# A change to a kernel

A Trainium2 kernel in raw Bass for eight cores. Each change is traced through the code before it is run; then its result is given, and at the end why.

## The inputs

From the reference program:

~~~python
kernel_name = 'mk_conv_seq_d4_conv_nchw512_r4_8c0bff'
~~~

The reference program's inputs, by name, type and shape, before any split over the cores:

~~~text
x: float32 [16, 128, 16, 16]
L0_conv_lpu_w: float32 [128, 1, 3, 3]
L0_conv_qkv_w: float32 [384, 128]
L0_conv_out_w: float32 [128, 128]
L0_conv_cpb_w1: float32 [128, 2]
L0_conv_cpb_w2: float32 [16, 128]
L0_conv_logits_scale: float32 [16, 1, 1]
L0_conv_gamma1: float32 [128]
L0_conv_beta1: float32 [128]
L0_conv_gamma2: float32 [128]
L0_conv_beta2: float32 [128]
L0_conv_pw1_w: float32 [512, 128]
L0_conv_dw_w: float32 [512, 1, 3, 3]
L0_conv_pw2_w: float32 [128, 512]
L0_conv_sr_scale: float32 []
L0_conv_sr_bias: float32 []
L0_conv_rs1: float32 [128]
L0_conv_rs2: float32 [128]
L1_conv_w1s: float32 [32, 128, 1, 1]
L1_conv_w1a: float32 [32, 32, 1, 1]
L1_conv_w2s: float32 [32, 32, 3, 3]
L1_conv_w2a: float32 [32, 32, 3, 3]
L1_conv_w3s: float32 [128, 32, 1, 1]
L1_conv_w3a: float32 [128, 128, 1, 1]
L1_conv_g1: float32 [32]
L1_conv_b1: float32 [32]
L1_conv_m1: float32 [32]
L1_conv_v1: float32 [32]
L1_conv_g2: float32 [32]
L1_conv_b2: float32 [32]
L1_conv_m2: float32 [32]
L1_conv_v2: float32 [32]
L1_conv_g3: float32 [128]
L1_conv_b3: float32 [128]
L1_conv_m3: float32 [128]
L1_conv_v3: float32 [128]
L2_conv_q1_w: float32 [64, 128]
L2_conv_q1_b: float32 [64]
L2_conv_bn1_g: float32 [64]
L2_conv_bn1_b: float32 [64]
L2_conv_bn1_m: float32 [64]
L2_conv_bn1_v: float32 [64]
L2_conv_q2_w: float32 [32, 64]
L2_conv_q2_b: float32 [32]
L2_conv_bn2_g: float32 [32]
L2_conv_bn2_b: float32 [32]
L2_conv_bn2_m: float32 [32]
L2_conv_bn2_v: float32 [32]
L2_conv_p1_w: float32 [64, 64]
L2_conv_p1_b: float32 [64]
L2_conv_fus_w: float32 [128, 128, 3, 3]
L2_conv_fus_b: float32 [128]
L2_conv_bn3_g: float32 [128]
L2_conv_bn3_b: float32 [128]
L2_conv_bn3_m: float32 [128]
L2_conv_bn3_v: float32 [128]
L2_conv_gamma: float32 [1]
L3_conv_Wq: float32 [128, 128]
L3_conv_bq: float32 [128]
L3_conv_Wk: float32 [128, 128]
L3_conv_bk: float32 [128]
L3_conv_Wv: float32 [128, 128]
L3_conv_bv: float32 [128]
L3_conv_Wo: float32 [128, 128]
L3_conv_bo: float32 [128]
~~~

## The kernel

This version passes the check below. Parts that the changes do not touch are left out, as marked.

~~~python
import math
from contextlib import ExitStack
import numpy as np
import concourse.bass as bass
from concourse import mybir
F32 = mybir.dt.float32
BF16 = mybir.dt.bfloat16
I32 = mybir.dt.int32
ALU = mybir.AluOpType
ACT = mybir.ActivationFunctionType
AX = mybir.AxisListType
CORES = 8
IMAGES, C, H, W = 16, 128, 16, 16
B = IMAGES // CORES
PX = H * W
NPX = B * PX
PH, PW = H + 2, W + 2
TAPS, CENTRE = 9, 4
NH, HD = 16, 8
WS, SHIFT = 8, 4
WT = WS * WS
HG = 4
RG = NH // HG
PAIR = 2 * WT
HID = 4 * C
HC = HID // C
DENSE, DEPTH = ((0, 1), (0, 1)), ((2, 3), (2, 3))
SPARSE = [0]
for depth in DEPTH:
# ... lines 30 to 35 stand in the diff
CPB = SIDE ** 2
P1 = 32
GR = 4
OS = P1 // GR
C2, C4 = C // 2, C // 4
TXW = C2 + C + C4
EW = C + C4
KX = 3
LN_EPS, BN_EPS, NORM_MIN = 8e-8, 1e-5, 1e-12
ROOT2 = float(np.float32(math.sqrt(2.0)))
PAR = ["lpu"] * TAPS + ["g1", "b1", "g2", "b2", "rs1", "rs2", "srs", "srb", "ls"] \
    + ["v"] * 6 + ["g"] * 6 + ["m"] * 6 + ["b"] * 6 + ["cb"] * 6 + ["p1b", "gamma", "bq", "bk", "bo", "bv"]
COL = {name: PAR.index(name) for name in PAR}
BNS = 6
RAWW = P1 + KX * P1 + C
ACT_OS = (1, 4, 6)
ACT_OUT = {o for i, o in enumerate(P1 * j + k for k in range(P1) for j in range(GR)) if i * 13 % 32 < 13}
PACKS = {
    "early": [("par", len(PAR)), ("ident", C), ("cw2", NH)],
    "attn": [("wqkv", 3 * C), ("same_head", C), ("headmask", HG), ("raw", RAWW)],
    "ffn": [("wo", C), ("pw1", HID), ("dwc", HC * TAPS), ("pw2", HC * C)],
    "adder": [("w1a", OS), ("w2a", TAPS * OS), ("w3a", C), ("sel8", OS * P1), ("sel32", 2 * P1 - 1), ("half8", P1), ("half32", C), ("fold", C)],
    "late": [("q1", C2), ("fus", TAPS * C), ("l3", 4 * C)],
}
WIDTH = {pack: sum(n for _, n in parts) for pack, parts in PACKS.items()}
INPUTS = {"x": (B, C, PX), "cpb": (2, C + CPB), "mask": (C - WT, 2 * PAIR + NH * WT), "dw": (len(DENSE[0]) * TAPS * C,), "narrow": (C2, KX * C4 + C2), **{p: (C, n) for p, n in WIDTH.items()}}
class Chain:
    def __init__(self, eng, sem):
        self.eng, self.sem, self.n = eng, sem, 0
    def mark(self, ins):
        self.n += 1
        ins.then_inc(self.sem, 1)
        return self.n
    def wait(self, n=None):
        self.eng.wait_ge(self.sem, self.n if n is None else n)
# ... lines 71 to 73 left out
def build(nc, dram, out):
    ctx = ExitStack()
    with ctx:
        def sb(name, shape, dt=F32):
            return ctx.enter_context(nc.sbuf_tensor(name, shape, dt))
        def sem(name):
            return ctx.enter_context(nc.semaphore(name))
        tiles = {p: sb(f"{p}_pack", [C, n]) for p, n in WIDTH.items()}
        part = {}
        for p, parts in PACKS.items():
            at = 0
            for name, n in parts:
# ... lines 86 to 93 left out
        sel8 = part["sel8"].rearrange("p (s o) -> p s o", s=OS)
        q1, l3 = part["q1"], part["l3"]
        fus = part["fus"].rearrange("p (t o) -> p t o", t=TAPS)
# ... lines 97 to 99 left out
        ffw = sb("ffw", [C, len(DENSE[0]), TAPS, C])
        narrow = sb("narrow", [C2, KX * C4 + C2])
        q2, p1 = narrow[:, 0:KX * C4], narrow[:, KX * C4:KX * C4 + C2]
        diag = sb("diag", [C, TAPS, C])
# ... lines 104 to 112 left out
        n1a, n2a, n3a = sb("n1a", [C, OS]), sb("n2a", [C, TAPS * OS]), sb("n3a", [C, C])
        w2_sum, half_w1, half_w2, half_w3 = sb("w2_sum", [C, OS]), sb("half_w1", [C, P1]), sb("half_w2", [C, P1]), sb("half_w3", [C, C])
# ... lines 115 to 118 left out
        lscale, eps_bn, eps_ln, one, y_bias, q_bias, o_bias, junk, mean_w = (small[:, 30 + i:31 + i] for i in range(9))
# ... lines 120 to 137 left out
        products = sb("products", [C, B, TAPS, H, W])
# ... lines 139 to 142 left out
        parts = sb("parts", [C, B, PX])
# ... lines 144 to 151 left out
        py1 = sb("py1", [C2 + 1, B, PX])
        mix = sb("mix", [C2 + 1, C2 + C4])
# ... lines 154 to 156 left out
        e_out = sb("e_out", [C2, B, EW])
# ... lines 158 to 160 left out
        x5 = sb("x5", [C, B, PX])
        q_s, k_s, vw = qn, kn, xw
        low3, sum4, rec4 = sb("low3", [C, B, 2]), sb("sum4", [C, B, 2]), sb("rec4", [C, B, 2])
        pix, pix_t = (t[:].rearrange("p b (h n) -> p b h n", h=2) for t in (qk_sq, qk_raw))
        result = sb("result", [C, B, PX])
        PB = ctx.enter_context(nc.psum_tensor("PB", [C, 8, NPX], F32))
        early_in, cpb_in, attn_in, ffn_in, adder_in, late_in, narrow_in, tab_out, pos_in, mask_in, stored = (
            sem(n) for n in ("early_in", "cpb_in", "attn_in", "ffn_in", "adder_in", "late_in", "narrow_in", "tab_out", "pos_in", "mask_in", "stored"))
        dw_in = [sem(f"dw_in{m}") for m in DENSE[0]]
        x_in = [sem(f"x_in{b}") for b in range(B)]
        dve_own, act_own, pool_own = sem("dve_own"), sem("act_own"), sem("pool_own")
        zeroed, ls_dve, diag_dve, diag_act, gate_pe, gate_dve, tab_pe, tab_act, ident_pool, sd_act, halves_dve, pw2_act, pw2m_act, ffw_pool, b2_pe, b2_act, \
            wvo_pe, wvo_act, maskl_pool, zeros_pool = (sem(n) for n in (
                "zeroed", "ls_dve", "diag_dve", "diag_act", "gate_pe", "gate_dve", "tab_pe", "tab_act", "ident_pool", "sd_act", "halves_dve", "pw2_act", "pw2m_act",
                "ffw_pool", "b2_pe", "b2_act", "wvo_pe", "wvo_act", "maskl_pool", "zeros_pool"))
        ls_act, t3_act, xw_pool, raw2_dve, wide_pool, x4p_pool, py2_pool = (sem(n) for n in ("ls_act", "t3_act", "xw_pool", "raw2_dve", "wide_pool", "x4p_pool", "py2_pool"))
        pad_act, lpu_pe, x1_act, x1_dve, selt_pe, qk_pe, qk_dve, v_pe, sq_act, nrm_pe, nrm_act, rnorm_dve, rnorm_pe, kn_dve, qbd_dve, qn_dve, qbd_act, vbd_act, score_pe, top_dve, sub_pe, exp_act, \
            prob_dve, pv_pe, ot_act, ot_dve, mean_dve, proj_pe = (sem(n) for n in (
                "pad_act", "lpu_pe", "x1_act", "x1_dve", "selt_pe", "qk_pe", "qk_dve", "v_pe", "sq_act", "nrm_pe", "nrm_act", "rnorm_dve", "rnorm_pe", "kn_dve", "qbd_dve", "qn_dve", "qbd_act", "vbd_act", "score_pe",
                "top_dve", "sub_pe", "exp_act", "prob_dve", "pv_pe", "ot_act", "ot_dve", "mean_dve", "proj_pe"))
        lsq_act, var_pe, sd1_act, res_act, x2_dve, hid_pe, hid_act, dense_pe, sums_dve, h2_act, h2_dve, y_pe = (sem(n) for n in (
# ... lines 182 to 189 stand in the diff
            attn_dve, gw_pe, gw_act, fus_pe, x5_act = (sem(n) for n in (
                "q1_pe", "py1_act", "fold_pe", "mix_dve", "q2_pe", "py2_act", "turn_pe", "tx_dve", "mixed_pe", "mixed_dve", "mixed_act", "energy_pe", "eout_dve",
                "eout_act", "fine_pe", "low_dve", "exp2_act", "attn_dve", "gw_pe", "gw_act", "fus_pe", "x5_act"))
        qk3_pe, vw_pe, q3_act, k3_dve, vw_dve, score3_pe, low3_dve, exp3_act, pix_dve, turn3_pe, pt_act, pt_dve, out3_pe, res_dve = (sem(n) for n in (
            "qk3_pe", "vw_pe", "q3_act", "k3_dve", "vw_dve", "score3_pe", "low3_dve", "exp3_act", "pix_dve", "turn3_pe", "pt_act", "pt_dve", "out3_pe", "res_dve"))
        def col(name, k=0, n=C):
            return par[0:n, COL[name] + k:COL[name] + k + 1]
        def bn(ap, k, lo=0, hi=C):
            return ap[lo:hi, k:k + 1]
        def inside(t, b):
            return t[:, b, 1:1 + H, 1:1 + W]
        def shifted(t, b, tap):
            return t[:, b, tap // KX:tap // KX + H, tap % KX:tap % KX + W]
        def rows(ap):
            return ap.rearrange("p (y x) -> p y x", y=H)
        def window_pair(b, p):
            base = x1[:, b, :]
            return bass.AP(base.tensor, base.offset + p * WS * W + SHIFT, [list(base.ap[0]), [WS, 2], [W, WS], [1, WS]])
        def bank(b, k):
            return PB[:, 4 * b + k]
        def by_head(b, p):
            return PB[:, 4 * b:4 * b + 4, 256 * p:256 * p + 256]
        def mixed(b):
            return PB[:, 4 * b + 3, 0:2 * (C2 + C4)].rearrange("p (h n) -> p h n", h=2)
        def energy(b):
            return PB[0:C2, 4 * b + 3, PX:PX + EW]
        def fine(b):
            return PB[:, 4 * b + 3, NPX - C4:NPX]
        taps = [CENTRE] + [t for t in range(TAPS) if t != CENTRE]
        DIAG_ACT = (1, 3, 5, 7)
        units = [(1, b, os) for b in range(B) for os in range(OS)] + [(2, t, os) for t in range(TAPS) for os in range(OS)] \
            + [(3, 0, P1 * j + k) for k in range(P1) for j in range(GR)]
        VECTOR, SCALAR = range(2)
        def engine(layer, u):
            return SCALAR if (u in ACT_OUT if layer == 3 else u in ACT_OS) else VECTOR
        count = [0, 0]
        numbered = []
        for unit in units:
            e = engine(unit[0], unit[2])
            numbered.append((*unit, e, count[e]))
            count[e] += 1
        def layer_units(layer, e, b=None):
            return [(tap, u, i) for l, tap, u, on, i in numbered if l == layer and on == e and (b is None or tap == b)]
        def spread_table(eng, y):
            return eng.dma_start(posraw[y * WS:y * WS + WS, :].rearrange("p (h n) -> p h n", h=NH), postab[:, :, (WS - 1 - y) * WS:(WS - 1 - y) * WS + WT])
        def summed(eng, layer, b=B - 1):
            for e, used in ((VECTOR, used_dve), (SCALAR, used_act)):
                eng.wait_ge(used, 1 + max(i for l, tap, _, on, i in numbered if on == e and l == layer and (l > 1 or tap == b)))
# ... lines 238 to 261 left out
        def _(pool):
            own = Chain(pool, pool_own)
            pool.memset(zeros[:, :], 0.0).then_inc(zeros_pool, 1)
            pool.memset(xp[:], 0.0).then_inc(zeroed, 1)
            for cell, value in ((eps_bn, BN_EPS), (eps_ln, LN_EPS), (one, 1.0), (junk, 1.0)):
                pool.memset(cell, value).then_inc(zeroed, 1)
            pool.memset(mean_w, 1.0 / C).then_inc(zeroed, 1)
            pool.wait_ge(early_in, 16)
            pool.tensor_copy(ident_b[:, :], ident).then_inc(ident_pool, 1)
            pool.tensor_scalar(bias_keys[0:WT].rearrange("k p (w i) -> k (p w) i", w=2), ident[0:WT, 0:WT].unsqueeze(1).to_broadcast([WT, 4, WT]), 16.0, None, ALU.mult).then_inc(ident_pool, 1)
            pool.wait_ge(gate_dve, 1)
            pool.memset(vbd[:], 0.0).then_inc(zeroed, 1)
            for b in range(B):
                if b == 0:
                    pool.wait_ge(x1_act, 2)
                else:
                    pool.wait_ge(x1_dve, 1)
                for p in range(2):
                    pool.tensor_copy(xw[:, b, p].rearrange("p (w y x) -> p w y x", w=2, y=WS), window_pair(b, p)).then_inc(xw_pool, 1)
            pool.wait_ge(attn_in, 16)
            pool.wait_ge(ls_act, 1)
# ... lines 283 to 288 stand in the diff
            def fuse(m):
                pool.tensor_tensor(ffw[:, m], ffw[:, m], pw1[:, C * m:C * m + C].unsqueeze(1).to_broadcast([C, TAPS, C]), ALU.mult).then_inc(ffw_pool, 1)
            centre(0)
            pool.wait_ge(ffn_in, 16)
            pool.wait_ge(score_pe, 1)
            fuse(0)
            centre(1)
            pool.wait_ge(sums_dve, 1)
            fuse(1)
            pool.wait_ge(raw2_dve, 1)
            pool.tensor_copy(shift1[:, :].rearrange("p (g o) -> p g o", g=GR), raw2[:, 0:P1].unsqueeze(1).to_broadcast([C, GR, P1])).then_inc(wide_pool, 1)
            for g in range(GR):
                pool.tensor_copy(shift2[:, :, P1 * g:P1 * g + P1], raw2[0:KX * P1, P1:P1 + KX * P1].rearrange("p (t o) -> p t o", t=KX)).then_inc(wide_pool, 1)
            pool.tensor_scalar(q_bias, col("bq"), float(C) ** -0.5, None, ALU.mult).then_inc(ffw_pool, 1)
            for b in range(B):
                pool.wait_ge(x4_act, b + 1)
                pool.tensor_copy(inside(x4p, b), rows(x4[:, b])).then_inc(x4p_pool, 1)
            pool.wait_ge(x4p_pool, B)
            for b in range(B):
                pool.wait_ge(py2_act, b + 1)
                for k in range(KX):
                    if b + k:
                        pool.wait_ge(py2_pool, KX * b + k)
                    lo, at = C4 * k, 2 + PW + 1 - k
                    dst = py2[lo:lo + C4, b, at:at + H * PW].rearrange("p (y x) -> p y x", x=PW)[:, :, 0:W]
                    pool.tensor_copy(dst, rows(py2_row[lo:lo + C4, b])).then_inc(py2_pool, 1)
        @block.scalar
        def _(act):
# ... lines 317 to 325 left out
            act.wait_ge(zeroed, 1)
            act.copy(inside(xp, 0), rows(x_raw[:, 0])).then_inc(pad_act, 1)
            act.wait_ge(tab_pe, 1)
            got = PB[0:NH, 3, 0:CPB]
            shifts = bass.AP(got.tensor, got.offset, [list(got.ap[0]), [1, WS], [SIDE, SIDE], [1, WS]])
            act.activation(tabs[:, :].rearrange("h (k r x) -> h k r x", k=WS, x=WS)[:, ::-1], shifts, ACT.Sigmoid).then_inc(tab_act, 1)
            act.wait_ge(zeroed, 6)
            act.activation(bn_sd, par[:, COL["v"]:COL["v"] + BNS], ACT.Sqrt, bias=eps_bn).then_inc(sd_act, 1)
            act.wait_ge(lpu_pe, 1)
            act.copy(x1[:, 0, 0:PX], PB[:, 0, 0:PX]).then_inc(x1_act, 1)
            act.copy(x1[:, 0, PX:PX + SHIFT], PB[:, 0, 0:SHIFT]).then_inc(x1_act, 1)
# ... lines 337 to 348 left out
            def values(b):
                for p in range(2):
                    base = vbd[:, 2 * b + p]
                    dst = bass.AP(base.tensor, base.offset, [list(base.ap[0]), [HG * P1, RG], [P1 + HD, HG], [1, HD]])
                    act.copy(dst, PB[:, 6, PX * b + C * p:PX * b + C * p + C].rearrange("k (r h d) -> k r h d", r=RG, h=HG)).then_inc(vbd_act, 1)
            def exps(b):
                for r in range(RG):
                    act.wait_ge(sub_pe, RG * b + r + 1)
                    act.activation(prob[:, b, r].rearrange("k p h i -> k (p h i)"), bank(b, r), ACT.Exp).then_inc(exp_act, 1)
            def residual(b):
                act.activation(res[:, b], x1[:, b, 0:PX], ACT.Identity, bias=col("b1"), scale=col("rs1")).then_inc(res_act, 1)
            def reorder(eng, b, half):
                dst = ot[:, b, (1 - half) * C:(1 - half) * C + C].rearrange("c (i p t) -> c p i t", i=4, p=2)
                return eng(dst, bank(b, 1 + half)[:, 0:C].rearrange("c (p i t) -> c p i t", p=2, i=4))
            act.wait_ge(zeroed, 7)
# ... lines 364 to 385 left out
            act.copy(y_bias, bank(0, 0)[:, NPX - 1:NPX]).then_inc(b2_act, 1)
            act.wait_ge(pv_pe, 2)
            reorder(act.copy, 0, 0).then_inc(ot_act, 1)
            act.activation(junk, junk, ACT.Sqrt)
            def norm1(b):
                act.wait_ge(proj_pe, b + 1)
                act.activation(ln_sq[:, b], bank(b, 3)[:, 0:PX], ACT.Square).then_inc(lsq_act, 1)
                act.wait_ge(var_pe, b + 1)
                act.activation(ln_r[:, b], bank(b, 0)[:, 0:2], ACT.Sqrt, bias=eps_ln).then_inc(sd1_act, 1)
                act.activation(normed[:, b], bank(b, 3)[:, 0:PX], ACT.Copy, scale=col("g1")).then_inc(lnt1_act, 1)
            def hidden(b):
                act.wait_ge(zeroed, 9)
                for i, m in enumerate(DEPTH[b]):
                    act.wait_ge(hid_pe, SPARSE[b] + i + 1)
                    act.copy(inside(hid, SPARSE[b] + i), rows(bank(b, m)[:, 0:PX])).then_inc(hid_act, 1)
# ... lines 401 to 403 left out
            def squared_relu(b, m):
                act.wait_ge(dense_pe, sum(len(d) for d in DENSE[0:b]) + m + 1)
                own.link(act.activation(h2[:, m, b], bank(b, m)[:, 0:PX], ACT.Relu))
                act.activation(h2[:, m, b], h2[:, m, b], ACT.Square).then_inc(h2_act, 1)
            def norm2(b):
                act.wait_ge(y_pe, b + 1)
                act.activation(ln_sq[:, b], bank(b, 2)[:, 0:PX], ACT.Square, bias=y_bias).then_inc(ysq_act, 1)
                act.wait_ge(yvar_pe, b + 1)
                act.activation(ln_r[:, b], bank(b, 1)[:, 0:2], ACT.Sqrt, bias=eps_ln).then_inc(ysd_act, 1)
                act.activation(normed[:, b], bank(b, 2)[:, 0:PX], ACT.Identity, bias=y_bias).then_inc(lnt2_act, 1)
            norm1(0)
            act.wait_ge(pv_pe, 4)
            reorder(act.copy, 1, 0).then_inc(ot_act, 1)
# ... lines 417 to 425 left out
            squared_relu(1, 0)
            def distance(src, bias, i):
                if i >= ACT_SLOTS:
                    act.wait_ge(used_act, i - ACT_SLOTS + 1)
                slot = act_slot[:, i % ACT_SLOTS]
                slot = slot.rearrange("p (b y x) -> p b y x", b=B, y=H) if len(src.shape) == 4 else slot
                slot = slot.rearrange("p (b n) -> p b n", b=B) if len(src.shape) == 3 else slot
                act.activation(slot[:, 0:PX] if len(src.shape) == 2 else slot, src, ACT.Abs, bias=bias, scale=0.5).then_inc(unit_act, 1)
            def first_units(b):
                for _, os, i in layer_units(1, SCALAR, b):
                    distance(t1[:, PX * b:PX * b + PX], n1a[:, os:os + 1], i)
            def first_relu(b):
                act.wait_ge(fold1_pe, b + 1)
                act.activation(a1x[:, b, 1:1 + H], rows(PB[0:KX * P1, 4 * b + 1, 0:PX]), ACT.Relu, bias=bn(bn_bias, 0, 0, KX * P1),
                               scale=bn(bn_nscale, 0, 0, KX * P1)).then_inc(a1_act, 1)
            act.wait_ge(zeroed, 11)
            act.wait_ge(c1_pe, 1)
            act.copy(t1[:, 0:PX], bank(0, 0)[:, 0:PX]).then_inc(t1_act, 1)
            act.wait_ge(halves_dve, 1)
            act.wait_ge(t1_act, 1)
# ... lines 446 to 451 stand in the diff
            act.wait_ge(c2_pe, 1)
            act.copy(inside(t2p, 0), rows(bank(0, 2)[:, 0:PX])).then_inc(t2_act, 1)
            first_relu(1)
            act.wait_ge(wvo_pe, 1)
            act.copy(wvo[:, :], PB[:, 7, 0:C]).then_inc(wvo_act, 1)
            act.activation(o_bias, PB[:, 7, C:C + 1], ACT.Identity, bias=col("bo")).then_inc(wvo_act, 1)
            act.wait_ge(t2_act, 1)
            act.wait_ge(t2_dve, 1)
            for tap, os, i in layer_units(2, SCALAR):
                distance(t2p[:, :, tap // KX:tap // KX + H, tap % KX:tap % KX + W], n2a[:, tap * OS + os:tap * OS + os + 1], i)
            act.activation(junk, junk, ACT.Exp)
            for b in range(B):
                act.wait_ge(fold2_pe, b + 1)
                act.activation(a2[:, b], PB[0:P1, 5 + b, 0:PX], ACT.Relu, bias=bn(bn_bias, 1, 0, P1), scale=bn(bn_nscale, 1, 0, P1)).then_inc(a2_act, 1)
            act.wait_ge(c3_pe, 1)
            act.copy(t3[:, 0:PX], PB[:, 0, 0:PX]).then_inc(t3_act, 1)
            act.wait_ge(t3_dve, 1)
            for _, o, i in layer_units(3, SCALAR):
                distance(PB[:, 0:B, 0:PX], n3a[:, o:o + 1], i)
            for b in range(B):
                act.wait_ge(sum3_dve, b + 1)
                act.activation(x4[:, b], sum3[:, b], ACT.Relu, bias=bn(bn_bias, 2)).then_inc(x4_act, 1)
            for b in range(B):
                act.wait_ge(q1_pe, b + 1)
                act.activation(py1[0:C2, b], PB[0:C2, 4 * b, 0:PX], ACT.Relu, bias=bn(bn_bias, 3, 0, C2), scale=bn(bn_scale, 3, 0, C2)).then_inc(py1_act, 1)
            act.wait_ge(mixed_pe, 2)
            act.copy(tx[:, 1, :, 0:C2], mixed(1)[:, :, 0:C2]).then_inc(mixed_act, 1)
            act.activation(tx[:, 1, :, C2 + C:TXW], mixed(1)[:, :, C2:C2 + C4], ACT.Relu).then_inc(mixed_act, 1)
            for b in range(B):
                act.wait_ge(q2_pe, b + 1)
                act.activation(py2_row[:, b], PB[0:KX * C4, 4 * b, PX:2 * PX], ACT.Relu, bias=bn(bn_bias, 4, 0, KX * C4), scale=bn(bn_scale, 4, 0, KX * C4)).then_inc(py2_act, 1)
            act.wait_ge(energy_pe, 2)
            act.activation(e_out[:, 1], energy(1), ACT.Identity, bias=col("p1b", 0, C2)).then_inc(eout_act, 1)
            for b in range(B):
                act.wait_ge(low_dve, b + 1)
                act.activation(attn[:, b], fine(b), ACT.Exp, bias=low[:, b:b + 1], scale=-1.0, accum_out=esum[:, b:b + 1]).then_inc(exp2_act, 1)
            for b in range(B):
                act.wait_ge(gw_pe, b + 1)
                act.copy(gw[:, b], PB[0:KX * C4, 4 * b + 1, 0:KX * C]).then_inc(gw_act, 1)
            for b in range(B):
# ... lines 492 to 500 left out
            for b in range(B):
                act.wait_ge(turn3_pe, b + 1)
                act.copy(pix_t[:, b, 0], PB[:, 4 * b + 3, 0:PX]).then_inc(pt_act, 1)
        @block.vector
        def _(dve):
# ... lines 506 to 509 left out
            for t in range(TAPS):
# ... lines 511 to 515 left out
            dve.wait_ge(zeroed, 1)
# ... lines 517 to 520 left out
            for k, t in enumerate(taps):
                tap = shifted(xp, 1, t)
                own.link(dve.scalar_tensor_tensor(acc, tap, col("lpu", t), acc if k else tap, ALU.mult, ALU.add))
# ... lines 524 to 534 left out
            def normalise(b):
                dve.wait_ge(rnorm_pe, 1)
                dve.wait_ge(qk_dve, b + 1)
                for k, (to, done) in enumerate(((qn, qn_dve), (kn, kn_dve))):
# ... lines 539 to 563 left out
            def halves():
                dve.wait_ge(adder_in, 16)
                own.mark(dve.tensor_scalar(n1a[:, :], w1a, -0.5, None, ALU.mult))
                own.link(dve.tensor_tensor(half_w1[:, :].rearrange("p (g s) -> p g s", g=GR), half8.rearrange("p (g s) -> p g s", g=GR),
                                           w1a.unsqueeze(1).to_broadcast([C, GR, OS]), ALU.mult))
                dve.sem_inc(halves_dve, 1)
            def halves_second():
                own.mark(dve.tensor_scalar(n2a[:, :], w2a, -0.5, None, ALU.mult))
                own.link(dve.tensor_reduce(w2_sum[:, :], w2a.rearrange("p (t s) -> p s t", t=TAPS), AX.X, ALU.add))
                dve.tensor_tensor(half_w2[:, :].rearrange("p (g s) -> p g s", g=GR), half8.rearrange("p (g s) -> p g s", g=GR),
                                  w2_sum[:, :].unsqueeze(1).to_broadcast([C, GR, OS]), ALU.mult).then_inc(halves_dve, 1)
# ... lines 575 to 602 left out
            def reorder(b):
                dve.wait_ge(pv_pe, 2 * b + 2)
                dst = ot[:, b, 0:C].rearrange("c (i p t) -> c p i t", i=4, p=2)
                dve.tensor_copy(dst, bank(b, 2)[:, 0:C].rearrange("c (p i t) -> c p i t", p=2, i=4)).then_inc(ot_dve, 1)
# ... lines 607 to 612 left out
            def norm1_end(b):
                dve.wait_ge(rep1_pe, b + 1)
                dve.wait_ge(lnt1_act, b + 1)
                own.link(dve.tensor_tensor(normed[:, b], normed[:, b], bank(b, 0)[:, 0:PX], ALU.mult))
                dve.wait_ge(res_act, b + 1)
                dve.wait_ge(zeroed, 8)
                dve.tensor_tensor(inside(x2p, b), rows(normed[:, b]), rows(res[:, b]), ALU.add).then_inc(x2_dve, 1)
            def depthwise(b, some):
                dve.wait_ge(hid_act, SPARSE[b] + len(DEPTH[b]))
                for k in some:
                    for i, m in enumerate(DEPTH[b]):
                        tap, acc = shifted(hid, SPARSE[b] + i, taps[k]), conv[:, SPARSE[b] + i]
                        if k:
                            own.wait(own.n - len(DEPTH[b]) + 1)
                        own.mark(dve.scalar_tensor_tensor(acc, tap, dwc[:, m, taps[k]:taps[k] + 1], acc if k else tap, ALU.mult, ALU.add))
                if TAPS - 1 in some:
                    own.wait()
                    for i, m in enumerate(DEPTH[b]):
                        acc = conv[:, SPARSE[b] + i]
                        dve.scalar_tensor_tensor(rows(h2[:, m, b]), acc, 0.0, acc, ALU.max, ALU.mult).then_inc(h2_dve, 1)
            def norm2(b):
                dve.wait_ge(ysd_act, b + 1)
                dve.reciprocal(ln_r[:, b], ln_r[:, b]).then_inc(rec2_dve, 1)
            def norm2_end(b):
                dve.wait_ge(rep2_pe, b + 1)
                dve.wait_ge(lnt2_act, b + 1)
                own.link(dve.tensor_tensor(normed[:, b], normed[:, b], bank(b, 1)[:, 0:PX], ALU.mult))
# ... lines 640 to 649 left out
            probabilities(0, range(2))
            row_sums(1)
            reorder(0)
            head_total(1)
            head_reciprocal(1)
            norm1(0)
            probabilities(1, range(0, 1))
            norm1_end(0)
            probabilities(1, range(1, 2))
            reorder(1)
            depthwise(0, range(0, DEPTH_CUTS[0]))
            norm1(1)
            depthwise(0, range(*DEPTH_CUTS))
            norm1_end(1)
            depthwise(0, range(DEPTH_CUTS[1], TAPS))
            depthwise(1, range(0, LATE_CUTS[0]))
            signs()
            halves()
            norm2(0)
            depthwise(1, range(*LATE_CUTS))
            norm2_end(0)
# ... lines 671 to 678 stand in the diff
                dve.tensor_copy(mix[C2:C2 + 1, C2:C2 + C4], PB[C2:C2 + 1, 3, 0:C4]).then_inc(mix_dve, 1)
            def distance(src, w, i):
                if i >= DVE_SLOTS:
                    dve.wait_ge(used_dve, i - DVE_SLOTS + 1)
                slot = dve_slot[:, i % DVE_SLOTS]
                slot = slot.rearrange("p (b y x) -> p b y x", b=B, y=H) if len(src.shape) == 4 else slot
                dve.tensor_scalar(slot[:, 0:PX] if len(src.shape) == 2 and src.shape[-1] == PX else slot, src, w, None, ALU.max).then_inc(unit_dve, 1)
# ... lines 686 to 694 stand in the diff
                dve.memset(a1x[2 * P1:3 * P1, b, 1:1 + H, W - 1:W], 0.0).then_inc(edge_dve, 1)
            dve.wait_ge(zeroed, 11)
# ... lines 697 to 703 stand in the diff
            dve.wait_ge(c1_pe, 2)
            dve.tensor_copy(t1[:, PX:2 * PX], bank(1, 0)[:, 0:PX]).then_inc(t1_dve, 1)
# ... lines 706 to 714 stand in the diff
            dve.wait_ge(t2_act, 1)
            dve.wait_ge(t2_dve, 1)
            for tap, os, i in layer_units(2, VECTOR):
                distance(t2p[:, :, tap // KX:tap // KX + H, tap % KX:tap % KX + W], w2a[:, tap * OS + os:tap * OS + os + 1], i)
            summed(dve, 2)
            for b in range(B):
                dve.tensor_copy(parts[:, b], PB[:, 4, PX * b:PX * b + PX]).then_inc(parts_dve, 1)
            dve.wait_ge(c3_pe, 2)
            dve.tensor_copy(t3[:, PX:2 * PX], PB[:, 1, 0:PX]).then_inc(t3_dve, 1)
            dve.wait_ge(t3_dve, 1)
            dve.wait_ge(t3_act, 1)
            for _, o, i in layer_units(3, VECTOR):
                distance(t3[:, :], w3a[:, o:o + 1], i)
            summed(dve, 3)
            for b in range(B):
                dve.scalar_tensor_tensor(sum3[:, b], PB[:, 3, PX * b:PX * b + PX], bn(bn_nscale, 2), x3[:, b], ALU.mult, ALU.add).then_inc(sum3_dve, 1)
            for b in range(B):
                dve.wait_ge(turn_pe, b + 1)
                dve.tensor_copy(tx[:, b, :, C2:C2 + C], PB[:, 4 * b + 1, 0:2 * C].rearrange("p (h n) -> p h n", h=2)).then_inc(tx_dve, 1)
            dve.wait_ge(mixed_pe, 1)
            dve.tensor_copy(tx[:, 0, :, 0:C2], mixed(0)[:, :, 0:C2]).then_inc(mixed_dve, 1)
            dve.tensor_scalar(tx[:, 0, :, C2 + C:TXW], mixed(0)[:, :, C2:C2 + C4], 0.0, None, ALU.max).then_inc(mixed_dve, 1)
            dve.wait_ge(energy_pe, 1)
            dve.tensor_scalar(e_out[:, 0], energy(0), col("p1b", 0, C2), None, ALU.add).then_inc(eout_dve, 1)
            for b in range(B):
                dve.wait_ge(fine_pe, b + 1)
                dve.tensor_reduce(low[:, b:b + 1], fine(b), AX.X, ALU.min).then_inc(low_dve, 1)
            for b in range(B):
                dve.wait_ge(exp2_act, b + 1)
                own.link(dve.reciprocal(erec[:, b:b + 1], esum[:, b:b + 1]))
# ... lines 745 to 766 left out
        def _(pe):
            mm = pe.matmul
            def keep_warm(k, count, held=False):
                for _ in range(count):
                    mm(PB[:, k], zeros[:, 0:C], zeros[:, :], start=not held, stop=not held, skip_group_check=True)
            pe.wait_ge(zeros_pool, 1)
            keep_warm(0, 9)
            pe.wait_ge(cpb_in, 16)
            mm(PB[:, 7, 0:CPB], cw1, table, start=True, stop=True).then_inc(gate_pe, 1)
            pe.wait_ge(diag_dve, TAPS - len(DIAG_ACT))
            pe.wait_ge(diag_act, len(DIAG_ACT))
            pe.wait_ge(pad_act, 1)
            for k, t in enumerate(taps):
                ins = mm(PB[:, 0, 0:PX], diag[:, t], shifted(xp, 0, t), start=k == 0, stop=k == TAPS - 1)
# ... lines 781 to 820 left out
            def biases(b, r):
                for p in range(2):
                    mm(bank(b, r)[:, 256 * p:256 * p + 256], bias_keys[:, p], posraw[:, 256 * r:256 * r + 256], start=p == 0, stop=False, skip_group_check=True)
            def score(b):
# ... lines 825 to 827 left out
                for p in range(2):
                    for r in range(RG):
                        for half in range(2):
                            lo, at = P1 * r, C * p + WT * half
                            ins = mm(PB[WT * half:WT * half + WT, 4 * b + r, 256 * p:256 * p + 256], kn[lo:lo + P1, b, at:at + WT], qbd[lo:lo + P1, b, :, at:at + WT],
                                     start=False, stop=False, tile_position=(lo, WT * half), skip_group_check=True)
                ins.then_inc(score_pe, 1)
            def less_maximum(b):
                pe.wait_ge(top_dve, 2 * b + 2)
                for r in range(RG):
                    mm(bank(b, r), ident_b[:, :], top[:, b].unsqueeze(2).to_broadcast([PAIR, 2, HG, WT]), start=False, stop=False, skip_group_check=True).then_inc(sub_pe, 1)
# ... lines 839 to 849 left out
            def project(b):
                pe.wait_ge(ot_act, b + 1)
                pe.wait_ge(ot_dve, b + 1)
                for e in range(2):
                    mm(bank(b, 3)[:, C * e:C * e + C], ot[:, b, e::2], wo, start=e == 0, stop=False, skip_group_check=True)
                pe.wait_ge(mean_dve, b + 1)
                for e in range(2):
                    ins = mm(bank(b, 3)[:, C * e:C * e + C], ot_sum[:, b, e:e + 1].to_broadcast([C, C]), wo_mean[:, :], start=False, stop=e == 1, skip_group_check=True)
                ins.then_inc(proj_pe, 1)
            def variance(b, k, ready, done):
                pe.wait_ge(ready, b + 1)
                for h in range(2):
                    ins = mm(bank(b, k)[:, h:h + 1], ln_sq[:, b, C * h:C * h + C], mean_w, start=True, stop=True)
                ins.then_inc(done, 1)
            def spread(b, k, ready, done):
                pe.wait_ge(ready, b + 1)
                for h in range(2):
                    ins = mm(bank(b, k)[:, C * h:C * h + C], ln_r[:, b, h:h + 1].to_broadcast([C, C]), ident, start=True, stop=True)
                ins.then_inc(done, 1)
# ... lines 869 to 887 left out
            keep_warm(3, 8)
            pe.wait_ge(pw2m_act, HC)
            for m in range(HC):
                ins = mm(bank(0, 0)[:, NPX - 1:NPX], pw2m[:, m], col("srb"), start=m == 0, stop=m == HC - 1)
            ins.then_inc(b2_pe, 1)
            keep_warm(3, 4)
            less_maximum(1)
            keep_warm(3, 5)
            attend(0, 0)
            attend(0, 1)
            keep_warm(3, 4)
            project(0)
            keep_warm(1, 3)
            variance(0, 0, lsq_act, var_pe)
            keep_warm(1, 3)
            spread(0, 0, rec1_dve, rep1_pe)
            attend(1, 0)
            def hidden(b):
                pe.wait_ge(x2_dve, b + 1)
                for m in DEPTH[b]:
                    mm(bank(b, m)[:, 0:PX], pw1[:, C * m:C * m + C], inside(x2p, b), start=True, stop=True).then_inc(hid_pe, 1)
            def dense(b, m, some):
                pe.wait_ge(ffw_pool, m + 1)
                for t in some:
                    ins = mm(bank(b, m)[:, 0:PX], ffw[:, m, t], shifted(x2p, b, t), start=t == 0, stop=t == TAPS - 1, skip_group_check=True)
                if TAPS - 1 in some:
                    ins.then_inc(dense_pe, 1)
            def second(b, some):
                pe.wait_ge(hid_act, SPARSE[b + 1])
                for m in some:
                    if m in DENSE[b]:
                        pe.wait_ge(h2_act, sum(len(d) for d in DENSE[0:b]) + m + 1)
                    else:
                        pe.wait_ge(h2_dve, sum(len(d) for d in DEPTH[0:b + 1]))
                    ins = mm(bank(b, 2)[:, 0:PX], pw2c[:, m], h2[:, m, b], start=m == SECOND[0], stop=m == SECOND[-1])
                if SECOND[-1] in some:
                    ins.then_inc(y_pe, 1)
            shift3 = raw2[0:P1, P1 + KX * P1:RAWW]
            ones = one.to_broadcast([C, NPX])
            started = set()
            def add(where, g, sel, src, n=NPX, at=0):
# ... lines 929 to 936 stand in the diff
                        j = u // P1
                        ins = mm(PB[P1 * j:P1 * j + P1, 3], sel32[:, P1 - 1 - u % P1:2 * P1 - 1 - u % P1], slot, start=False, stop=False,
                                 tile_position=(0, P1 * j), skip_group_check=True)
                    elif l == 2:
                        ins = add(4, k % GR, sel8[:, u], slot)
                    else:
                        ins = add(4 * b + 3, k % GR, sel8[:, u], slot[:, 0:PX], PX)
                    ins.then_inc(used_act if on else used_dve, 1)
# ... lines 945 to 957 stand in the diff
                    ins = mm(rows(PB[P1 * dx:P1 * dx + P1, 4 * b + 1, 0:PX])[:, :, at:at + n], fold[:, 0:P1], rows(parts[:, b])[:, :, src:src + n], start=True, stop=True,
                             tile_position=(0, P1 * dx), skip_group_check=True)
                ins.then_inc(fold1_pe, 1)
            def shift_second(b):
                pe.wait_ge(edge_dve, 2 * b + 2)
# ... lines 963 to 970 stand in the diff
            attend(1, 1)
            dense(0, 0, range(1, DENSE_CUTS[0]))
            project(1)
            dense(0, 0, range(*DENSE_CUTS))
            variance(1, 0, lsq_act, var_pe)
            dense(0, 0, range(DENSE_CUTS[1], TAPS))
            spread(1, 0, rec1_dve, rep1_pe)
            dense(0, 1, range(0, HIDDEN_CUT))
            hidden(1)
            dense(0, 1, range(HIDDEN_CUT, TAPS))
            dense(1, 0, range(0, NORM2_CUTS[0]))
            second(0, SECOND)
            dense(1, 0, range(*NORM2_CUTS))
            variance(0, 1, ysq_act, yvar_pe)
            dense(1, 0, range(NORM2_CUTS[1], TAPS))
            spread(0, 1, rec2_dve, rep2_pe)
            dense(1, 1, range(0, SHIFT_CUT))
            pe.wait_ge(wide_pool, 1 + GR)
            shift_first(0)
            dense(1, 1, range(SHIFT_CUT, TAPS))
            pe.wait_ge(b2_act, 1)
# ... lines 992 to 1029 stand in the diff
            mm(PB[:, 3], half_t3[:, :], a2[:].rearrange("p b n -> p (b n)"), start=False, stop=False, skip_group_check=True)
            gather(3)
            pe.wait_ge(narrow_in, 16)
            def own_taps(b, some):
                for t in some:
                    mm(PB[:, 4 * b + 2, 0:PX], fus[:, t], shifted(x4p, b, t), start=t == 0, stop=False, skip_group_check=True)
            for b in range(B):
                pe.wait_ge(x4_act, b + 1)
                mm(PB[0:C2, 4 * b, 0:PX], q1, x4[:, b], start=True, stop=True).then_inc(q1_pe, 1)
            for b in range(B):
                for h in range(2):
                    ins = pe.transpose(PB[:, 4 * b + 1, C * h:C * h + C], x4[:, b, C * h:C * h + C], ident)
                ins.then_inc(turn_pe, 1)
            for b in range(B):
                pe.wait_ge(py1_act, b + 1)
                for h in range(2):
                    ins = mm(mixed(b)[:, h], py1[:, b, C * h:C * h + C], mix[:, :], start=True, stop=True, skip_group_check=True)
                ins.then_inc(mixed_pe, 1)
            for b in range(B):
                mm(PB[0:KX * C4, 4 * b, PX:2 * PX], q2, py1[0:C2, b], start=True, stop=True).then_inc(q2_pe, 1)
            for b in range(B):
                pe.wait_ge(tx_dve, b + 1)
                pe.wait_ge(mixed_dve if b == 0 else mixed_act, 2)
                for h in range(2):
                    ins = mm(energy(b), tx[:, b, h, 0:C2], tx[:, b, h, C2:TXW], start=h == 0, stop=h == 1)
# ... lines 1055 to 1091 left out
            keep_warm(2, 6)
# ... lines 1093 to 1105 left out
def layout(a):
# ... lines 1107 to 1116 left out
    one = lambda v: np.broadcast_to(np.ravel(v), (C,))
# ... lines 1118 to 1120 left out
    cols = list(l0("lpu_w").reshape(C, TAPS).T)
# ... lines 1122 to 1128 left out
    out_of = grp[:, None] * OS + np.arange(OS)[None]
    w1a = l1("w1a").reshape(P1, P1)[out_of, ch[:, None]]
    w2a = l1("w2a").reshape(P1, P1, TAPS)[out_of, ch[:, None]].transpose(0, 2, 1).reshape(C, TAPS * OS)
# ... lines 1132 to 1150 left out
    half8 = np.where((grp[:, None] == outs // OS) & np.array([o % OS not in ACT_OS for o in outs])[None], -0.5, 0.0)
    half32 = np.broadcast_to(np.array([0.0 if o in ACT_OUT else -0.5 for o in range(C)]), (C, C))
    got = {
# ... lines 1154 to 1156 left out
        "wo": l0("out_w").T, "pw1": l0("pw1_w").T, "dwc": l0("dw_w").reshape(HC, C, TAPS).transpose(1, 0, 2).reshape(C, HC * TAPS),
        "pw2": l0("pw2_w").T.reshape(HC, C, C).transpose(1, 0, 2).reshape(C, HC * C),
        "w1a": w1a, "w2a": w2a, "w3a": turned(l1("w3a")), "sel8": (outs[None, None] == out_of[:, :, None]).reshape(C, OS * P1),
        "sel32": np.broadcast_to(np.arange(2 * P1 - 1) == P1 - 1, (C, 2 * P1 - 1)), "half8": half8, "half32": half32, "fold": ch[:, None] == ch[None],
        "q1": l2("q1_w").T, "fus": l2("fus_w").reshape(C, C, TAPS).transpose(1, 2, 0).reshape(C, TAPS * C),
        "l3": np.concatenate([l3("Wq").T, l3("Wk").T, l3("Wv"), l3("Wo").T], 1)}
    packs = {p: np.concatenate([np.asarray(got[n], np.float32) for n, _ in parts], 1) for p, parts in PACKS.items()}
    return {**packs, "mask": np.concatenate([keys.reshape(C - WT, 2 * PAIR), queries.reshape(C - WT, NH * WT)], 1), "cpb": np.concatenate([l0("cpb_w1").T, tab.T], 1), "dw": l0("dw_w").reshape(HC, C, TAPS)[list(DENSE[0])].transpose(0, 2, 1).ravel(),
            "narrow": np.concatenate([np.tile(l2("q2_w").T, (1, KX)), l2("p1_w").T], 1)}
def kernel(**inputs):
# ... lines 1167 to 1175 left out
    r = run(nc, per_core, core_ids=list(range(CORES)))
    return np.concatenate([r.results[c]["out"] for c in range(CORES)], 0).reshape(IMAGES, C, H, W)
~~~

## The check

Each version is built for the chip and then run in the instruction-level simulator with its race detector on. The run must end, and the outputs must be finite and agree with the reference within bounds. A version can fail by a data race, a semaphore race, a deadlock, NaN or inf, wrong values, a read of memory that it has not written, or a refusal by the build. The simulator fills memory that was never written with NaN and refuses most reads of bytes that still belong to an earlier tile. The race detector takes semaphore waits and drains, with what follows from them, as order. Queue order serves between TensorE's matmuls and transposes, except in the row-tile case below; on another engine it does not order a compute instruction's write after an earlier compute instruction's read, whatever the distance. It also counts as data races, when nothing orders them, two engines on one PSUM bank and 32-partition quadrant, reads included; two matmuls from different row tiles of one tiling mode into one bank and quadrant; and two Pool instructions in which different Q7 cores both read or both write the same 16 partitions, the cores being counted from each operand's start partition. A wait on an engine's compute instruction covers its earlier compute instructions. Most reads of SBUF or PSUM bytes last written under another tensor's name are refused, padding included.

## Change 1, to the kernel above

~~~diff
--- before.py
+++ after.py
@@ -30,6 +30,7 @@
     SPARSE.append(SPARSE[-1] + len(depth))
 DENSE_CUTS, HIDDEN_CUT, DEPTH_CUTS = (4, 6), 2, (3, 5)
 NORM2_CUTS, LATE_CUTS, SHIFT_CUT = (4, 7), (6, 8), 5
+AHEAD, SUMS_AHEAD = 4, 5
 SECOND = (0, 2, 3, 1)
 BIASES_FIRST = 3
 SIDE = 2 * WS - 1
@@ -182,8 +183,8 @@
             "lsq_act", "var_pe", "sd1_act", "res_act", "x2_dve", "hid_pe", "hid_act", "dense_pe", "sums_dve", "h2_act", "h2_dve", "y_pe"))
         rec1_dve, rep1_pe, lnt1_act, rec2_dve, rep2_pe, lnt2_act = (sem(n) for n in ("rec1_dve", "rep1_pe", "lnt1_act", "rec2_dve", "rep2_pe", "lnt2_act"))
         ysq_act, yvar_pe, ysd_act, yres_act, x3_dve = (sem(n) for n in ("ysq_act", "yvar_pe", "ysd_act", "yres_act", "x3_dve"))
-        c1_pe, t1_act, t1_dve, parts_dve, fold1_pe, a1_act, edge_dve, c2_pe, t2_act, t2_dve, fold2_pe, a2_act, c3_pe, t3_dve, sum3_dve, x4_act = (
-            sem(n) for n in ("c1_pe", "t1_act", "t1_dve", "parts_dve", "fold1_pe", "a1_act", "edge_dve", "c2_pe", "t2_act", "t2_dve", "fold2_pe", "a2_act",
+        c1_pe, t1_act, t1_dve, parts_dve, parts_act, fold1_pe, a1_act, edge_dve, c2_pe, t2_act, t2_dve, fold2_pe, a2_act, c3_pe, t3_dve, sum3_dve, x4_act = (
+            sem(n) for n in ("c1_pe", "t1_act", "t1_dve", "parts_dve", "parts_act", "fold1_pe", "a1_act", "edge_dve", "c2_pe", "t2_act", "t2_dve", "fold2_pe", "a2_act",
                              "c3_pe", "t3_dve", "sum3_dve", "x4_act"))
         unit_dve, unit_act, used_dve, used_act = (sem(n) for n in ("unit_dve", "unit_act", "used_dve", "used_act"))
         q1_pe, py1_act, fold_pe, mix_dve, q2_pe, py2_act, turn_pe, tx_dve, mixed_pe, mixed_dve, mixed_act, energy_pe, eout_dve, eout_act, fine_pe, low_dve, exp2_act, \
@@ -283,6 +284,10 @@
             pool.tensor_scalar(maskl, headmask, lscale, None, ALU.mult).then_inc(maskl_pool, 1)
             for t in (x2p, hid, a1x, t2p, x4p, py2):
                 pool.memset(t[:], 0.0).then_inc(zeroed, 1)
+            pool.wait_ge(zeroed, 13)
+            pool.memset(py1[C2:C2 + 1], 1.0).then_inc(zeroed, 1)
+            pool.memset(mix[C2:C2 + 1, 0:C2], 0.0).then_inc(zeroed, 1)
+            pool.wait_ge(zeroed, 15)
             def centre(m):
                 pool.wait_ge(dw_in[m], 16)
                 own.link(pool.tensor_scalar(ffw[:, m, CENTRE], ffw[:, m, CENTRE], 1.0, None, ALU.add))
@@ -446,6 +451,8 @@
             first_units(0)
             squared_relu(1, 1)
             norm2(1)
+            summed(act, 1, 0)
+            act.copy(parts[:, 0], bank(0, 3)[:, 0:PX]).then_inc(parts_act, 1)
             first_relu(0)
             act.wait_ge(t1_dve, 1)
             first_units(1)
@@ -671,8 +678,6 @@
             depthwise(1, range(LATE_CUTS[1], TAPS))
             def mixer():
                 dve.wait_ge(narrow_in, 16)
-                dve.memset(py1[C2:C2 + 1], 1.0).then_inc(mix_dve, 1)
-                dve.memset(mix[C2:C2 + 1, 0:C2], 0.0).then_inc(mix_dve, 1)
                 dve.tensor_copy(mix[0:C2, 0:C2], p1).then_inc(mix_dve, 1)
                 dve.wait_ge(fold_pe, 1)
                 dve.tensor_tensor(mix[0:C2, C2:C2 + C4], q2[:, 0:C4], PB[0:C2, 3, 0:C4], ALU.mult).then_inc(mix_dve, 1)
@@ -686,9 +691,6 @@
             def first_units(b):
                 for _, os, i in layer_units(1, VECTOR, b):
                     distance(t1[:, PX * b:PX * b + PX], w1a[:, os:os + 1], i)
-            def first_sums(b):
-                summed(dve, 1, b)
-                dve.tensor_copy(parts[:, b], bank(b, 3)[:, 0:PX]).then_inc(parts_dve, 1)
             def edges(b):
                 dve.wait_ge(a1_act, b + 1)
                 dve.memset(a1x[0:P1, b, 1:1 + H, 0:1], 0.0).then_inc(edge_dve, 1)
@@ -697,7 +699,6 @@
             dve.wait_ge(t1_act, 1)
             first_units(0)
             batch_norms()
-            first_sums(0)
             norm2(1)
             norm2_end(1)
             edges(0)
@@ -706,9 +707,10 @@
             dve.wait_ge(t1_dve, 1)
             first_units(1)
             halves_second()
-            first_sums(1)
+            summed(dve, 1, 1)
+            dve.tensor_copy(parts[:, 1], bank(1, 3)[:, 0:PX]).then_inc(parts_dve, 1)
+            edges(1)
             mixer()
-            edges(1)
             halves_third()
             dve.wait_ge(c2_pe, 2)
             dve.tensor_copy(inside(t2p, 1), rows(bank(1, 2)[:, 0:PX])).then_inc(t2_dve, 1)
@@ -929,8 +931,9 @@
                 lo, first = P1 * g, (where, g) not in started
                 started.add((where, g))
                 return mm(PB[lo:lo + P1, where, at:at + n], sel, src, start=first, stop=False, tile_position=(0, lo), skip_group_check=True)
-            def gather(layer, b=None):
-                for k, (l, tap, u, on, i) in enumerate(v for v in numbered if v[0] == layer and (b is None or v[1] == b)):
+            def gather(layer, b=None, lo=0, hi=None):
+                chosen = [v for v in numbered if v[0] == layer and (b is None or v[1] == b)]
+                for k, (l, tap, u, on, i) in list(enumerate(chosen))[lo:hi]:
                     pe.wait_ge(unit_act if on else unit_dve, i + 1)
                     slot = act_slot[:, i % ACT_SLOTS] if on else dve_slot[:, i % DVE_SLOTS]
                     if l == 3:
@@ -945,13 +948,13 @@
             def shift_first(b):
                 pe.wait_ge(x3_dve, b + 1)
                 mm(bank(b, 0)[:, 0:PX], shift1[:, :], x3[:, b], start=True, stop=True).then_inc(c1_pe, 1)
-            def first_layer(b):
+            def first_layer(b, count=OS):
                 pe.wait_ge(t1_act if b == 0 else t1_dve, 1)
                 add(4 * b + 3, 0, half8, t1[:, PX * b:PX * b + PX], PX)
                 add(4 * b + 3, 1, half_w1[:, :], ones[:, 0:PX], PX)
-                gather(1, b)
+                gather(1, b, 0, count)
             def fold_first(b):
-                pe.wait_ge(parts_dve, b + 1)
+                pe.wait_ge(parts_act if b == 0 else parts_dve, 1)
                 for dx in range(KX):
                     at, src = max(0, 1 - dx), max(0, dx - 1)
                     n = W - abs(dx - 1)
@@ -963,8 +966,8 @@
                 for dy in range(KX):
                     ins = mm(bank(b, 2)[:, 0:PX], shift2[:, dy], a1x[:, b, dy:dy + H], start=dy == 0, stop=dy == KX - 1)
                 ins.then_inc(c2_pe, 1)
-            def second_sums(b):
-                for t in range(TAPS):
+            def second_sums(b, some):
+                for t in some:
                     add(4, t % GR, half8, t2p[:, b, t // KX:t // KX + H, t % KX:t % KX + W], PX, PX * b)
             hidden(0)
             dense(0, 0, range(0, 1))
@@ -992,38 +995,43 @@
             second(1, SECOND)
             pe.wait_ge(halves_dve, 1)
             pe.wait_ge(adder_in, 16)
-            first_layer(0)
+            first_layer(0, AHEAD)
             variance(1, 1, ysq_act, yvar_pe)
+            gather(1, 0, AHEAD)
+            spread(1, 1, rec2_dve, rep2_pe)
             fold_first(0)
-            spread(1, 1, rec2_dve, rep2_pe)
+            keep_warm(0, 1)
+            shift_first(1)
             mm(PB[0:C2, 3, 0:C4], bn(bn_scale, 4, 0, C4).to_broadcast([C4, C2]), ident[0:C4, 0:C4], start=True, stop=True, tile_position=(0, 0))
             mm(PB[C2:C2 + P1, 3, 0:C4], bn(bn_bias, 4, 0, C4).to_broadcast([C4, P1]), ident[0:C4, 0:C4], start=True, stop=True, tile_position=(0, C2),
                skip_group_check=True).then_inc(fold_pe, 1)
-            keep_warm(0, 2)
-            shift_first(1)
             shift_second(0)
             first_layer(1)
             for g in range(GR - 1):
                 add(4, g, zeros[:, 0:P1], zeros[:, :])
             pe.wait_ge(halves_dve, 2)
             add(4, 3, half_w2[:, :], ones)
+            pe.wait_ge(t2_act, 1)
+            second_sums(0, range(0, SUMS_AHEAD))
             fold_first(1)
+            second_sums(0, range(SUMS_AHEAD, TAPS))
             pe.wait_ge(late_in, 16)
             mm(PB[:, 7, 0:C], l3[:, 2 * C:3 * C], l3[:, 3 * C:4 * C], start=True, stop=True)
             mm(PB[:, 7, C:C + 1], l3[:, 3 * C:4 * C], col("bv"), start=True, stop=True).then_inc(wvo_pe, 1)
-            pe.wait_ge(t2_act, 1)
-            second_sums(0)
             shift_second(1)
             pe.wait_ge(halves_dve, 3)
-            pe.wait_ge(mix_dve, 5)
+            pe.wait_ge(zeroed, 15)
+            pe.wait_ge(mix_dve, 3)
             mm(PB[:, 3], half_w3[:, :], ones, start=True, stop=False, skip_group_check=True)
             keep_warm(0, 1)
             pe.wait_ge(t2_dve, 1)
-            second_sums(1)
+            second_sums(1, range(TAPS))
             gather(2)
-            for b in range(B):
-                pe.wait_ge(parts_dve, B + b + 1)
+            keep_warm(2, 2)
+            for b in range(B):
+                pe.wait_ge(parts_dve, 1 + b + 1)
                 mm(PB[0:P1, 5 + b, 0:PX], fold[:, 0:P1], parts[:, b], start=True, stop=True).then_inc(fold2_pe, 1)
+            keep_warm(2, 2)
             for b in range(B):
                 pe.wait_ge(a2_act, b + 1)
                 mm(PB[:, b, 0:PX], shift3, a2[:, b], start=True, stop=True).then_inc(c3_pe, 1)
~~~

### Trace

1. The hunks, in order.
   - Constants `AHEAD, SUMS_AHEAD = 4, 5`.
   - New semaphore `parts_act`: 17 targets and 17 strings, in the same order.
   - Pool: wait `zeroed` 13, memset row 64 of `py1` and of `mix[.., 0:64]`, wait 15.
   - Scalar: `summed(act, 1, 0)`, then a copy of bank 3 to `parts[:, 0]`.
   - Vector: two memsets leave `mixer`; `first_sums` goes; only `parts[:, 1]` is copied; `edges(1)` precedes `mixer`.
   - TensorE: `gather` gets `lo, hi`; `first_layer` gets `count`; `fold_first` waits by image; `second_sums` takes a tap range.
   - TensorE schedule: `first_layer(0)` is cut around `variance(1,1)`; `spread(1,1)` moves ahead of `fold_first(0)`; `shift_first(1)` precedes the two fold matmuls; `second_sums(0)` is split; the waits become `zeroed` 15, `mix_dve` 3 and `parts_dve` 2 and 3; `keep_warm(2, 2)` appears twice.

2. Count `zeroed`. `xp` gives 1, the four cells 5, `mean_w` 6, `vbd` 7. The loop `x2p, hid, a1x, t2p, x4p, py2` gives 8 to 13, then `py1` 14 and `mix` 15. The printed waits 1, 6, 7, 8, 9 and 11 keep their meaning, because the new increments are last and Pool alone raises it.

3. Could the new Pool memsets clash between Q7 cores? Each operand starts at partition 64, so counted from the start its partitions fall to core 0, while the full-height memsets give 64 to 79 to core 4. `pool.wait_ge(zeroed, 13)` stands before them and `pool.wait_ge(zeroed, 15)` after them, ahead of `centre(0)`. The two memsets use the same core. The Trainium skill (GPSIMD Engine Reference) says that consecutive Pool instructions are no barrier between Q7 cores. The operands are SBUF, legal for Pool.

4. Who now fills `py1` and `mix` before PE reads all 65 rows? Scalar writes `py1[0:C2]`; Pool writes row 64. The Vector engine writes `mix[0:C2, 0:C2]`, `mix[0:C2, C2:]` and `mix[C2, C2:]`, which is three increments, matching `mix_dve` 3. Pool writes `mix[C2, 0:C2]`, disjoint columns. PE waits `zeroed` 15 and `mix_dve` 3 before layer 3, hence before `mixed`. All bytes are covered.

5. Run `gather` for image 0. Layer 1 has eight units; ACT_OS (1, 4, 6) gives Scalar i = 0..2 and Vector os 0, 2, 3, 5, 7 gives i = 0..4. `list(enumerate(chosen))[0:4]` takes k = 0..3, and `[4:None]` takes k = 4..7, so `k % GR` is preserved. Groups 0 and 1 in bank 3 were started by the two `add` calls, groups 2 and 3 start at k = 2 and 3. In the second part nothing starts again. For image 1 `count` = 8 takes everything; layers 2 and 3 take everything.

6. Is `parts[:, 0]` copied too early? `summed(act, 1, 0)` waits `used_dve` 5 and `used_act` 3. Unit 7 is Vector i = 4, the last matmul into bank 3, so the copy follows them all. The next PE write to bank 3 is the fold matmul, behind `fold_first(0)`, which waits `parts_act` 1. No collision on bank 3.

7. Can that wait on Scalar deadlock? Scalar has already issued `first_units(0)`, `squared_relu(1,1)` and `norm2(1)`. PE: `second(1)`, units 0..3, `variance(1,1)` needing `ysq_act` 2, which Scalar gives before waiting `yvar_pe` 2. Then units 4..7, all produced by both engines beforehand. `spread(1,1)` needs `rec2_dve` 2: Vector passes `first_units(0)`, `batch_norms()` and `norm2(1)`, which waits only `ysd_act` 2. Scalar's copy then frees `fold_first(0)`. The chain advances.

8. The removed `first_sums(0)` sat after `batch_norms()`, and its `parts_dve` carried `bn_bias` and `bn_nscale` to `first_relu(0)`. Is that order lost? `fold_first(0)` now rests on `parts_act`, which says nothing of `batch_norms`. But PE runs `spread(1, 1, rec2_dve, rep2_pe)` first, and the reciprocal raising `rec2_dve` to 2 follows `batch_norms()` on Vector; a wait covers earlier instructions. So `fold1_pe` 1 implies the constants are written. The fold matmuls reading `bn_scale` and `bn_bias` come later still.

9. The same block also held Vector until the image 0 sums ended. Now `norm2(1)` may run sooner, touching only `ln_r[:, 1]`, ordered by `ysd_act` 2. `norm2_end(1)` waits `rep2_pe` 2, and `spread` follows all eight units on PE. Slot reuse keeps its own `used_dve` wait.

10. `parts` is later overwritten by Vector in layer 2. `summed(dve, 2)` waits on layer 2 matmuls, which follow both `fold_first` calls on PE, and PE had waited `parts_act`. Both the Scalar write and the PE reads are ordered. Counts: `parts[:, 1]` gives `parts_dve` 1, layer 2 gives 2 and 3; PE waits `1 + b + 1` = 2, 3.

11. Banks after the reordering. `spread(1,1)` writes bank 5 after `rec2_dve` 2, which follows Scalar's read. `fold_first(0)` writes bank 1, whose last reader is behind `x3_dve` 1. `keep_warm(0, 1)` writes bank 0, read by Scalar under `t1_act`, waited in `first_layer(0)`. `shift_first(1)` writes bank 4, as before; Vector's read raises `t1_dve`, waited before layer 2's first add there. `fold_first(1)` writes bank 5 after `x3_dve` 2.

12. Does the split of `second_sums(0)` close a cycle? PE waits `t2_act` 1 before `fold_first(1)`. Scalar's `t2` copy needs `first_relu(0)`, `first_units(1)` and `c2_pe` 1 from `shift_second(0)`, already issued. It precedes `first_relu(1)`, which is what needs `fold_first(1)`. Vector copies `parts[:, 1]` without waiting for `a1_act` 2, then `edges(1)`. No cycle. Taps 0..4 then 5..8 cover all nine, groups 0..3 already started by `zeros` and `half_w2`.

13. `edges(1)` before `mixer`: it needs `a1_act` 2, from `fold1_pe` 2. PE reaches that without `mix_dve`, which it awaits only before `half_w3`. Vector's reads of bank 3 are covered by `mix_dve` 3.

14. `keep_warm(2, 2)` overwrites bank 2. Its last reader is Scalar's `t2` copy, behind `t2_act` 1. The following matmuls, through `gather(3)`, use banks 5, 6, 0, 1 and 3; Scalar's `distance` in layer 3 reads banks 0 and 1. The next use of bank 2 is `own_taps`, with `start` on t = 0. Bodies of some left-out Vector lines are unseen, but nothing printed leans on the removed waits.

15. The riskiest new access is Scalar's `first_relu(0)` reading the batch-norm constants after the Vector increment vanished; `spread(1, 1, rec2_dve, rep2_pe)` ahead of `fold_first(0)` closes it. With no fault found, the forecast is a pass.

Verdict before the run: it passes the check (chance of passing: 90 in 100).

### Result

The version passed the check. It also gave the right result on a Trainium2 chip.

## Why change 1 passed

A near version failed with a data race:

~~~text
RaceCondition: Serialization hazard (Pool instruction with Q7 core 4 writing SBUF partitions 64-79 then Pool instruction with Q7 core 0 writing SBUF partitions 64-79): the earlier instruction is Pool instruction #26 and engine Pool is only synchronized with Pool instructions through #11 when the current instruction issues; two Q7 cores both reading, or both writing, the same 16 SBUF partitions at the same time can corrupt data and hang the Pool engine (seen on trn2 hardware). Make the Pool engine wait for the earlier instruction's completion before it issues the current one.
Earlier instruction:
[cut]
~~~

From that version to this one:

~~~diff
--- before.py
+++ after.py
@@ -285,6 +285,8 @@
             for t in (x2p, hid, a1x, t2p, x4p, py2):
                 pool.memset(t[:], 0.0).then_inc(zeroed, 1)
+            pool.wait_ge(zeroed, 13)
             pool.memset(py1[C2:C2 + 1], 1.0).then_inc(zeroed, 1)
             pool.memset(mix[C2:C2 + 1, 0:C2], 0.0).then_inc(zeroed, 1)
+            pool.wait_ge(zeroed, 15)
             def centre(m):
                 pool.wait_ge(dw_in[m], 16)
@@ -466,6 +468,4 @@
                 distance(t2p[:, :, tap // KX:tap // KX + H, tap % KX:tap % KX + W], n2a[:, tap * OS + os:tap * OS + os + 1], i)
             act.activation(junk, junk, ACT.Exp)
-            summed(act, 2)
-            act.copy(parts[:, 1], PB[:, 4, PX:2 * PX]).then_inc(parts_act, 1)
             for b in range(B):
                 act.wait_ge(fold2_pe, b + 1)
@@ -473,5 +473,5 @@
             act.wait_ge(c3_pe, 1)
             act.copy(t3[:, 0:PX], PB[:, 0, 0:PX]).then_inc(t3_act, 1)
-            act.wait_ge(c3_pe, 2)
+            act.wait_ge(t3_dve, 1)
             for _, o, i in layer_units(3, SCALAR):
                 distance(PB[:, 0:B, 0:PX], n3a[:, o:o + 1], i)
@@ -720,5 +720,6 @@
                 distance(t2p[:, :, tap // KX:tap // KX + H, tap % KX:tap % KX + W], w2a[:, tap * OS + os:tap * OS + os + 1], i)
             summed(dve, 2)
-            dve.tensor_copy(parts[:, 0], PB[:, 4, 0:PX]).then_inc(parts_dve, 1)
+            for b in range(B):
+                dve.tensor_copy(parts[:, b], PB[:, 4, PX * b:PX * b + PX]).then_inc(parts_dve, 1)
             dve.wait_ge(c3_pe, 2)
             dve.tensor_copy(t3[:, PX:2 * PX], PB[:, 1, 0:PX]).then_inc(t3_dve, 1)
@@ -1029,5 +1030,5 @@
             keep_warm(2, 2)
             for b in range(B):
-                pe.wait_ge(parts_dve if b == 0 else parts_act, 2)
+                pe.wait_ge(parts_dve, 1 + b + 1)
                 mm(PB[0:P1, 5 + b, 0:PX], fold[:, 0:P1], parts[:, b], start=True, stop=True).then_inc(fold2_pe, 1)
             keep_warm(2, 2)
~~~

The easiest place to break is Pool. The rule comes from the message and the check: two Pool instructions must not have different Q7 cores write the same 16 partitions with nothing ordering them, and cores are counted from each operand's start partition. `pool.memset(py1[C2:C2 + 1], 1.0)` starts at partition 64, so core 0 serves it. A Pool write that starts at partition 0 and reaches that far gives 64-79 to core 4.

The six loop memsets bring `zeroed` to 13 (1 for `xp`, 4 cells, `mean_w`, `vbd`, then 6), so `pool.wait_ge(zeroed, 13)` completes every one of them before the `py1` memset. The near version lacks that wait, and its message reports core 4 then core 0 writing 64-79, with Pool synchronized only through #11. The message names no tensor. A later write by core 0 to 64-79 has to start at partition 64, and right after the loop the printed Pool writes that do so are the memsets of `py1` and then `mix`. The only Pool lines in which the two versions differ are the two waits; the other differences are in the Scalar, Vector and TensorE handling of `parts` and `t3`, which the message does not concern.

`pool.wait_ge(zeroed, 15)` guards the opposite order: core 0 on row 64, then `centre(0)` writing `ffw`, declared `[C, ...]`, where core 4 serves 64-79. A version lacking only this wait was not run. The GPSIMD page agrees that consecutive Pool instructions are no barrier between cores. The passing version was also right on a chip.

The trace in hindsight. The forecast was right. Step 3 decided it: it placed row 64 on core 0 and partitions 64 to 79 of full-height writes on core 4, and named both waits; step 2 gives the counts 13 and 15 that make them complete. Step 3 takes the loop tiles as full height though their shapes are left out; the message's core 4 fits that. Step 8 rests on the left-out body of `batch_norms`, and step 11 on the left-out lines that raise `x3_dve`. The pass settles both for the simulator's check. Step 15 ranked the batch-norm read as riskiest, a read that the near run does not test.

To carry over. When a memset of a row that starts at a nonzero partition moves to Pool, count the Q7 cores from each operand's start and look for a completion wait on both sides of it, against the Pool instructions before and after.
